# A change to a kernel

A Trainium2 kernel in raw Bass. Each change is traced through the code before it is run; then its result is given, and at the end why.

## The inputs

From the reference program:

~~~python
kernel_name = 'mk_adaln_ffn_d2_seqx_r4_35e4f6'
~~~

The reference program's inputs, by name, type and shape:

~~~text
x: float32 [8, 256, 1024]
itok_B_1_14: int32 [8]
itok_B_1_7: int32 [8]
L0_cond_weight: float32 [16, 1024, 1024]
L0_ffn_gamma: float32 [1024]
L0_ffn_beta: float32 [1024]
L0_ffn_w1: float32 [1024, 1024]
L0_ffn_b1: float32 [1024]
L0_ffn_w3: float32 [1024, 1024]
L0_ffn_b3: float32 [1024]
L1_cond_weight: float32 [1024, 1024]
L1_cond_bias: float32 [1024]
L1_cond_lora_a_weights: float32 [8, 16, 1024]
L1_cond_lora_b_weights: float32 [8, 1024, 16]
L1_cond_scaling_factors: float32 [8]
L1_ffn_W_res: float32 [16, 1024]
L1_ffn_W_pre: float32 [4, 1024]
L1_ffn_W_post: float32 [4, 1024]
L1_ffn_H_res_base: float32 [4, 4]
L1_ffn_H_pre_base: float32 [4]
L1_ffn_H_post_base: float32 [4]
L1_ffn_gate: float32 [1]
L1_ffn_W_branch: float32 [256, 256]
~~~

## The kernel

This version passes the check below. Parts that the changes do not touch are left out, as marked.

~~~python
from contextlib import ExitStack
import concourse.bass as bass
from concourse import mybir
F32 = mybir.dt.float32
F32R = mybir.dt.float32r
BF16 = mybir.dt.bfloat16
I32 = mybir.dt.int32
ALU = mybir.AluOpType
ACT = mybir.ActivationFunctionType
AX = mybir.AxisListType
P = 128
LN_EPS = 1e-5
RMS_EPS = 1.1920929e-07
QMAX = 127.0
Q_FLOOR = 1e-8
ROUND = 1.5 * 2.0 ** 23
INV_TAU = 10.0
SINKHORN = 50
def adaln_ffn(nc, x_tok, x_tr, cond_w, ids_cond, ids_lora, gamma, beta, w1, b1, w3, b3, base_w, base_w_nat,
              lora_a, lora_bt, lora_b_nat, bias_row, bias_col, scaling, head_w, head_base, gate, branch_w, out):
    NB, _, NTOK, D = x_tok.shape
    KC = D // P
    PAIRS = KC // 2
    S = NTOK * P
    NT = NB * NTOK
    H2 = D // 2
    NA, RANK = lora_bt.shape[0], lora_bt.shape[1]
    NS = 4
    C = D // NS
    NH = head_w.shape[2]
    NR = NS * NS
    LO, LZ = 2 * 32, 3 * 32
    VC = 32
    GROUP = NT // 2
    HG = GROUP // 2
    MIX = 4
    HALF = NB // 2
    TQ = P // NS
    SEL_BANK = 4
    BLK = 3
    BY_ACT = (5, 6, 7)
    AHEAD = 4
    x1_dram = nc.dram_tensor("x1_scratch", (NT, P, D), F32).ap()
    y_dram = nc.dram_tensor("y_scratch", (NT, P, D), F32).ap()
    sw_dram = nc.dram_tensor("wscale_scratch", (2, KC, P), F32).ap()
    c_dram = nc.dram_tensor("lorahead_scratch", (NA, RANK, NH), F32).ap()
    cb_dram = nc.dram_tensor("biashead_scratch", (1, NH), F32).ap()
    def wait(eng, sem, n):
        if isinstance(n, int) and n <= 0:
            return
        eng.wait_ge(sem, n)
    with ExitStack() as ctx:
        def sb_in(c, name, shape, dt):
            return c.enter_context(nc.sbuf_tensor(name, shape, dt))
        part_s = ctx.enter_context(ExitStack())
        stage = [sb_in(part_s, f"stage{i}", [P, D], F32) for i in range(2 * KC)]
        ST = len(stage)
# ... lines 58 to 63 left out
        def sb(name, shape, dt):
            return sb_in(rest, name, shape, dt)
        def sem(name):
            return ctx.enter_context(nc.semaphore(name))
        PS = ctx.enter_context(nc.psum_tensor("PS", [P, 8, H2], F32))
        T_BANK, O_BANK, LL_BANK, LG_BANK = 4, 6, 6, 7
        BOTH = KC + 4
        def stage_bank(m):
            return O_BANK if m < BOTH and m % 2 else T_BANK
# ... lines 73 to 88 left out
        def sa(name, shape, dt):
            return sb_in(part_a, name, shape, dt)
# ... lines 91 to 95 left out
        hbuf = [sa(f"hbuf{t}", [P, D], F32) for t in range(NTOK)]
        gbuf = [sa(f"gbuf{t}", [P, D], F32) for t in range(NTOK)]
        x1buf = [sa(f"x1buf{t}", [P, D], F32) for t in range(NTOK)]
        xres = sa("xres", [P, NTOK, D], F32)
        qT = [sa(f"qT{t}", [P, KC, P], BF16) for t in range(NTOK)]
        bnst = sa("bnst", [P, NTOK, 12], F32)
        lnst = sa("lnst", [P, NTOK, 12], F32)
        q2st = sa("q2st", [P, NTOK, 4], F32)
        wsc = sa("wsc", [P, 3, 2 * KC], F32)
        w24 = sa("w24", [P, KC, NH], F32)
        bcol = sa("bcol", [P, KC], F32)
        csb = sa("csb", [P, 2, NH], F32)
        part_a.close()
        estage = sb("estage", [LZ, D + NH], F32)
        es = sb("es", [P, D + NH], F32R)
        e_scale = sb("e_scale", [LZ, 1], F32)
        ls = sb("ls", [P, S], F32R)
        wbst = sb("wbst", [P, 2, C], F32)
        wb_hi = sb("wb_hi", [P, 2, C], F32R)
        wb_lo = sb("wb_lo", [P, 2, C], F32R)
        fbuf = sb("fbuf", [P, S], F32)
        a_st = sb("a_st", [P, KC, RANK], F32)
        xp = [sb(f"xp{t}", [P, C], F32) for t in range(NTOK)]
        xpT_hi = sb("xpT_hi", [P, NTOK, 2, P], F32R)
        xpT_lo = sb("xpT_lo", [P, NTOK, 2, P], F32R)
        over_w1 = sb("over_w1", [P, 334], F32)
        sq = sb("sq", [P, D], F32)
        hd = sb("hd", [P, 8, NTOK], F32)
        sm = sb("sm", [P, NTOK, 2, NS], F32)
        smr = sb("smr", [P, 3, NTOK * 2], F32)
        hp = sb("hp", [P, NT, 2, NS], F32)
        kmat = [sb(f"kmat{i}", [P, HG, NS, NS], F32) for i in range(2)]
        kmat_t = [sb(f"kmat_t{i}", [P, HG, NS, NS], F32) for i in range(2)]
        kprod = [sb(f"kprod{i}", [P, HG, NS, NS], F32) for i in range(2)]
        ksum = [sb(f"ksum{i}", [P, HG, NS], F32) for i in range(2)]
        ka = [sb(f"ka{i}", [P, HG, NS], F32) for i in range(2)]
        kb = [sb(f"kb{i}", [P, HG, NS], F32) for i in range(2)]
        hres = [sb(f"hres{g}", [P, GROUP, NS, NS], F32) for g in range(2)]
        skz = sb("skz", [P, GROUP, NS, NS], F32)
        ska = sb("ska", [P, 2, GROUP, NS], F32)
        hz = sb("hz", [P, NTOK, NH], F32)
        my = [sb(f"my{i}", [P, NS, C], F32) for i in range(MIX)]
        mr = [sb(f"mr{i}", [P, NS, C], F32) for i in range(MIX)]
        sel = sb("sel", [P, P, NS], F32)
        mask_r = sb("mask_r", [P, NS], F32)
        hsr = sb("hsr", [P, 2, 2, GROUP * NS, NS], F32)
        mask = sb("mask", [P, TQ], F32)
        br = sb("br", [P, NB, NTOK * C], F32)
        post = [sb(f"post{i}", [P, P, NS], F32) for i in range(2)]
        blk = [sb(f"blk{i}", [P, NS, TQ, NS], F32) for i in range(BLK)]
        def last_blk(i):
            return my[i % MIX][:, :, P * (i // MIX):P * (i // MIX + 1)].rearrange("p j (t q) -> p j t q", q=NS)
        hs = sb("hs", [P, NS, GROUP, NS], F32)
        rest.close()
        part_w.close()
        ny = [sb_in(ctx, f"ny{i}", [P, NS, C], F32) for i in range(GROUP)]
        nr = [sb_in(ctx, f"nr{i}", [P, NS, C], F32) for i in range(GROUP)]
        vec_ld, bias_ld, ids_ld, ones_set = sem("vec_ld"), sem("bias_ld"), sem("ids_ld"), sem("ones_set")
        id_zero, id_set = sem("id_zero"), sem("id_set")
        misc_ld, wb_split, b_set, b_ld = sem("misc_ld"), sem("wb_split"), sem("b_set"), sem("b_ld")
        st_ld = [sem(f"st_ld{i}") for i in range(ST)]
        st_max, st_inv, st_q, st_T, st_ev = sem("st_max"), sem("st_inv"), sem("st_q"), sem("st_T"), sem("st_ev")
        swst, swld = sem("swst"), sem("swld")
        v_mm, v_sb, v_T, v_hi, v_lo = sem("v_mm"), sem("v_sb"), sem("v_T"), sem("v_hi"), sem("v_lo")
        c_mm, c_sb, c_st = sem("c_mm"), sem("c_sb"), sem("c_st")
        wld = [sem(f"wld{i}") for i in range(PAIRS)]
        whi_done, wlo_done, l0_pair, l0_evac = sem("whi_done"), sem("wlo_done"), sem("l0_pair"), sem("l0_evac")
        ln_step, ln_sqrt, q1_done, q2_done = sem("ln_step"), sem("ln_sqrt"), sem("q1_done"), sem("q2_done")
        t1_done, e1_done, m1_done, o1_done = sem("t1_done"), sem("e1_done"), sem("m1_done"), sem("o1_done")
        t3_done, e3_done, m3_done, o3_done = sem("t3_done"), sem("e3_done"), sem("m3_done"), sem("o3_done")
        g_pre, g_act, g_step = sem("g_pre"), sem("g_act"), sem("g_step")
        xr_ld, xb3_done, x1_done = sem("xr_ld"), sem("xb3_done"), sem("x1_done")
        x1_st = [sem(f"x1_st{t}") for t in range(NTOK)]
        x1n_ld = [sem(f"x1n_ld{t}") for t in range(NTOK)]
        xt_done, xh_done, xl_done = sem("xt_done"), sem("xh_done"), sem("xl_done")
        a_ld, a_hi, a_lo, e_ld, e_hi, e_lo = sem("a_ld"), sem("a_hi"), sem("a_lo"), sem("e_ld"), sem("e_hi"), sem("e_lo")
        ll_done, f_done, ls_done = sem("ll_done"), sem("f_done"), sem("ls_done")
        l1_done, lg_done, y_ev, ss_done = sem("l1_done"), sem("lg_done"), sem("y_ev"), sem("ss_done")
        hd_step, hd_sqrt, hd_exp, xp_step = sem("hd_step"), sem("hd_sqrt"), sem("hd_exp"), sem("xp_step")
        xpT_done, xph_done, xpl_done, br_done = sem("xpT_done"), sem("xph_done"), sem("xpl_done"), sem("br_done")
        br_ev = sem("br_ev")
        y_st = [sem(f"y_st{t}") for t in range(NTOK)]
        sk_step, sk_exp = sem("sk_step"), sem("sk_exp")
        k_step = [sem(f"k_step{i}") for i in range(2)]
        my_ld = [sem(f"my_ld{i}") for i in range(MIX)]
        o_st = [sem(f"o_st{i}") for i in range(MIX)]
        sel_set, mask_set = sem("sel_set"), sem("mask_set")
        hs_mm, hs_step, post_done, blk_done = sem("hs_mm"), sem("hs_sb"), sem("post_done"), sem("blk_done")
        pm_done, pm_ev, nblk_done, fm_done = sem("pm_done"), sem("pm_ev"), sem("nblk_done"), sem("fm_done")
        nx_ld = [sem(f"nx_ld{i}") for i in range(GROUP)]
        ny_ld = [sem(f"ny_ld{i}") for i in range(GROUP)]
        f_add, ablk_done = sem("f_add"), sem("ablk_done")
        n_st = sem("n_st")
        b_zero = sem("b_zero")
        gate_step, gate_exp = sem("gate_step"), sem("gate_exp")
        block = ctx.enter_context(nc.Block())
        B_LOADS = 7
        NW = 2 * KC
        NST = 3 * KC
        LN_OPS = 13
        G_OPS = 3
        HD_OPS = 14
        K_OPS = 6
        SK_OPS = 12
        B_ITERS = 12
        @block.sync
        def _(sp):
            sp.dma_start(ids[0:1, 0, :], ids_cond).then_inc(ids_ld, 16)
            sp.dma_start(ids[0:1, 1, :], ids_lora).then_inc(ids_ld, 16)
            def load_w(s, pr):
                load_w_only(s, pr)
                load_x(s, pr)
            def load_x(s, pr):
                xs = x_tr[s:s + 1, :, 2 * pr:2 * pr + 2, :].rearrange("a p c n -> (a p) c n")
                sp.dma_start(x_raw[pr][:, :, :], xs).then_inc(wld[pr], 16)
            def load_w_only(s, pr):
                a = sp.value_load(ids[0:1, 0, bass.ds(s, 1)], min_val=0, max_val=cond_w.shape[0] - 1)
                if s == HALF:
                    sp.wait_ge(wlo_done, pr + 1)
                else:
                    wait(sp, l0_pair, (s - 1) * PAIRS + pr + 1)
                src = cond_w[bass.ds(a, 1), :, 2 * pr:2 * pr + 2, :].rearrange("a p c n -> (a p) c n")
                sp.dma_start(w_raw[pr][:, :, :], src).then_inc(wld[pr], 16)
            def load_base(pr):
                sp.wait_ge(l0_pair, (HALF - 1) * PAIRS + pr + 1)
                sp.dma_start(w_raw[pr][:, :, :], base_w[:, 2 * pr:2 * pr + 2, :]).then_inc(wld[pr], 16)
            def load_stage(m):
                sp.dma_start(stage[m][:, :], (w1, w3)[m // KC][m % KC]).then_inc(st_ld[m], 16)
            def load_nat(c):
                sp.wait_ge(st_T, 2 * (c + 1))
                sp.dma_start(stage[c][:, :], base_w_nat[c]).then_inc(st_ld[c], 16)
            def store_scales(w):
                sp.wait_ge(st_inv, KC * (w + 1))
                with nc.allow_non_contiguous_dma(reason="1024 scales, once"):
                    sp.dma_start(sw_dram[w].rearrange("c p -> p c"), wsc[:, 1, KC * w:KC * (w + 1)]).then_inc(swst, 16)
            def load_scales(w, v):
                sp.wait_ge(swst, 16 * (w + 1))
                sp.dma_start(vecs[:, v, :], sw_dram[w:w + 1].rearrange("w c p -> w (c p)").to_broadcast([P, D])
                             ).then_inc(swld, 16)
            def load_xres(s):
                wait(sp, x1_done, NTOK * s)
                sp.dma_start(xres[:, :, :], x_tok[bass.ds(s, 1), :, :, :].rearrange("a p t n -> (a p) t n")).then_inc(xr_ld, 16)
            def store_x1(s, t):
                sp.wait_ge(x1_done, NTOK * s + t + 1)
                sp.dma_start(x1_dram[bass.ds(NTOK * s + t, 1), :, :].rearrange("a p n -> (a p) n"),
                             x1buf[t][:, :]).then_inc(x1_st[t], 16)
            load_x(0, 0)
            load_stage(0)
            sp.wait_ge(ids_ld, 32)
            load_w_only(0, 0)
            load_stage(1)
# ... lines 247 to 279 left out
            def step_a(s):
                load_w(s + 1, 0)
                load_w(s + 1, 1)
                store_x1(s - 2, 0)
                load_w(s + 1, 2)
                store_x1(s - 2, 1)
                load_w(s + 1, 3)
                load_xres(s - 1)
# ... lines 288 to 308 left out
            def load_x1n(b, t):
                sp.wait_ge(x1_st[t], b * 16 + 16)
                wait(sp, xt_done, b * 4 + (2 * t - 2))
                sp.dma_start(x1n[t][:, :], x1_dram[bass.ds(NTOK * b + t, 1), :, :].rearrange("a p n -> (a p) n")
                             ).then_inc(x1n_ld[t], 16)
            def load_lora(b):
                a = sp.value_load(ids[0:1, 1, bass.ds(b, 1)], min_val=0, max_val=NA - 1)
                wait(sp, a_lo, b)
                sp.dma_start(a_st[:, :, :], lora_a[bass.ds(a, 1), :, :, :].rearrange("a p c r -> (a p) c r")).then_inc(a_ld, 16)
                wait(sp, e_lo, b)
                for r in (0, 32, 64):
                    sp.dma_start(estage[r:r + RANK, 0:D], lora_bt[bass.ds(a, 1), :, :].rearrange("a r n -> (a r) n")).then_inc(e_ld, 16)
                    sp.dma_start(estage[r:r + RANK, D:D + NH], c_dram[bass.ds(a, 1), :, :].rearrange("a r n -> (a r) n")).then_inc(e_ld, 16)
                    sp.dma_start(e_scale[r:r + RANK, :], scaling[bass.ds(a, 1), :].to_broadcast([RANK, 1])).then_inc(e_ld, 16)
            def store_y(b):
                for t in range(NTOK):
                    sp.wait_ge(xp_step, 8 * b + 7 + t)
                    sp.dma_start(y_dram[bass.ds(NTOK * b + t, 1), :, :].rearrange("a p n -> (a p) n"), y[t][:, :]
                                 ).then_inc(y_st[t], 16)
            def step_b(b, first=False, last=False):
                if not first:
                    store_y(b - 1)
                if not last:
                    for t in range(NTOK):
                        load_x1n(b + 1, t)
                    load_lora(b + 1)
# ... lines 335 to 344 left out
                load_x1n(1, t)
            sp.wait_ge(b_set, 1)
            for r in (RANK, 32 + RANK, 64 + RANK):
                sp.dma_start(estage[r:r + 1, 0:D], bias_row).then_inc(b_ld, 16)
                sp.dma_start(estage[r:r + 1, D:D + NH], cb_dram).then_inc(b_ld, 16)
            sp.dma_start(wbst[:, :, :], branch_w).then_inc(b_ld, 16)
            load_lora(0)
            store_x1(NB - 1, 0)
            store_x1(NB - 1, 1)
            load_lora(1)
            for b in range(1, NB - 1):
                step_b(b)
            step_b(NB - 1, last=True)
            def streams(a):
                return a.rearrange("(j t) (r c) -> (t r) j c", j=NS, r=NS)
            def load_mix(j):
                i = j % MIX
                sp.dma_start(my[i][:, :, :], streams(y_dram[j])).then_inc(my_ld[i], 16)
                sp.dma_start(mr[i][:, :, :], streams(x1_dram[j])).then_inc(my_ld[i], 16)
            def load_last_x(i):
                sp.dma_start(nr[i][:, :, :], streams(x1_dram[GROUP + i])).then_inc(nx_ld[i], 16)
            def load_last_y(i):
                sp.dma_start(ny[i][:, :, :], streams(y_dram[GROUP + i])).then_inc(ny_ld[i], 16)
            for t in range(NTOK):
                sp.wait_ge(y_st[t], 16 * (NB - 1))
            sp.wait_ge(wlo_done, PAIRS)
            for j in range(MIX):
                load_mix(j)
            sp.wait_ge(l1_done, 4 * NB)
            for i in range(GROUP):
                load_last_x(i)
            store_y(NB - 1)
            for i in range(GROUP - NTOK):
                load_last_y(i)
            for t in range(NTOK):
                sp.wait_ge(y_st[t], 16 * NB)
            for i in range(GROUP - NTOK, GROUP):
                load_last_y(i)
            for j in range(GROUP):
                sp.wait_ge(pm_ev, AHEAD + j + 1)
                sp.dma_start(streams(out[j]), mr[j % MIX][:, :, :]).then_inc(o_st[j % MIX], 16)
                if j + MIX < GROUP:
                    sp.wait_ge(o_st[j % MIX], 16 * (j // MIX + 1))
                    load_mix(j + MIX)
            for i in range(GROUP):
                sp.wait_ge(f_add, i + 1)
                sp.dma_start(streams(out[GROUP + i]), nr[i][:, :, :]).then_inc(n_st, 16)
            for i in range(MIX):
                sp.wait_ge(o_st[i], GROUP // MIX * 16)
            sp.wait_ge(n_st, 16 * GROUP)
        @block.gpsimd
        def _(pool):
            nc.gpsimd.memset(ident[:, :], 0.0).then_inc(id_zero, 1)
            pool.wait_ge(id_zero, 1)
            nc.gpsimd.affine_select(out=ident[:, :], in_=ident[:, :], compare_op=ALU.not_equal, fill=1.0,
                                    base=0, pattern=[[-1, P]], channel_multiplier=1).then_inc(id_set, 1)
            def split_lo(pr):
                pool.wait_ge(whi_done, pr + 1)
                nc.gpsimd.tensor_tensor(w_lo[pr][:, :, :], w_raw[pr][:, :, :], w_hi[pr][:, :, :],
                                        ALU.subtract).then_inc(wlo_done, 1)
            def add_b3(s):
                pool.wait_ge(xr_ld, 16 * (s + 1))
                for t in range(NTOK):
                    nc.gpsimd.tensor_tensor(xres[:, t, :], xres[:, t, :], vecs[:, V_B3, :], ALU.add).then_inc(xb3_done, 1)
            pool.wait_ge(bias_ld, 16 * 2)
            for s in range(HALF - 2):
                add_b3(s)
            split_lo(0)
            split_lo(1)
            add_b3(HALF - 2)
            split_lo(2)
            split_lo(3)
            for s in range(HALF - 1, NB):
                add_b3(s)
            def lora_lo(b):
                pool.wait_ge(a_hi, b + 1)
                nc.gpsimd.tensor_tensor(av_lo[:, :, 0:RANK], a_st[:, :, :], av_hi[:, :, 0:RANK],
                                        ALU.subtract).then_inc(a_lo, 1)
            pool.wait_ge(l0_pair, PAIRS * NB)
            pool.wait_ge(m1_done, 4 * NB)
            nc.gpsimd.memset(estage[:, :], 0.0)
            nc.gpsimd.memset(e_scale[:, :], 1.0)
            nc.gpsimd.memset(es[:, :].bitcast(F32), 0.0)
            nc.gpsimd.memset(ls[:, :].bitcast(F32), 0.0).then_inc(b_zero, 1)
            pool.wait_ge(b_zero, 1)
            nc.gpsimd.memset(ls[0:32, :].bitcast(F32), 1.0)
            nc.gpsimd.memset(ls[32:64, :].bitcast(F32), 1.0).then_inc(b_set, 1)
            for b in range(NB):
                lora_lo(b)
        @block.scalar
        def _(act):
            def split_hi(pr):
                act.wait_ge(wld[pr], 32 * HALF + 16)
                nc.scalar.activation(w_hi[pr][:, :, :], w_raw[pr][:, :, :], ACT.Copy).then_inc(whi_done, 1)
            def evac_stage(m):
                wq = (w1q, w3q)[m // KC]
                for h in range(2):
                    act.wait_ge(st_T, 2 * m + h + 1)
                    nc.scalar.activation(wq[:, 4 * h:4 * h + 4, (m % KC) * P:(m % KC + 1) * P],
                                         PS[:, stage_bank(m) + h, :].rearrange("p (c n) -> p c n", c=4),
                                         ACT.Identity, bias=round_c[:, 1:2]).then_inc(st_ev, 1)
            def evac_l0(s, t):
                act.wait_ge(l0_pair, PAIRS * (s + 1))
                wait(act, t1_done, 4 * (s - 1) + 2 * t + 2)
                nc.scalar.activation(hbuf[t][:, :].rearrange("p (b n) -> p b n", b=2), PS[:, 2 * t:2 * t + 2, :],
                                     ACT.Copy).then_inc(l0_evac, 1)
            def ln_root(s, t):
                j = NTOK * s + t
                act.wait_ge(ln_step, LN_OPS * j + 4)
                nc.scalar.activation(lnst[:, t, 3:4], lnst[:, t, 2:3], ACT.Sqrt).then_inc(ln_sqrt, 1)
            def quant1(s, t):
                act.wait_ge(ln_step, LN_OPS * (NTOK * s + t + 1))
                nc.scalar.activation(hbuf[t][:, :], hbuf[t][:, :], ACT.Identity, bias=round_c[:, 0:1],
                                     scale=lnst[:, t, 9:10]).then_inc(q1_done, 1)
            def gelu(s, t):
                act.wait_ge(g_pre, NTOK * s + t + 1)
                nc.scalar.activation(gbuf[t][:, :], gbuf[t][:, :], ACT.Gelu).then_inc(g_act, 1)
            def quant2(s, t):
                act.wait_ge(g_step, G_OPS * (NTOK * s + t + 1))
                nc.scalar.activation(gbuf[t][:, :], gbuf[t][:, :], ACT.Identity, bias=round_c[:, 0:1],
                                     scale=q2st[:, t, 2:3]).then_inc(q2_done, 1)
            def evac_T(s, t, which):
                done, ev = (t1_done, e1_done) if which == 1 else (t3_done, e3_done)
                if which == 1:
                    wait(act, m3_done, 4 * (s - 1) + 2 * t + 2)
                else:
                    act.wait_ge(m1_done, 4 * s + 2 * t + 2)
                for h in range(2):
                    act.wait_ge(done, 4 * s + 2 * t + h + 1)
                    nc.scalar.activation(qT[t][:, 4 * h:4 * h + 4, :],
                                         PS[:, T_BANK + h, :].rearrange("p (c n) -> p c n", c=4),
                                         ACT.Identity, bias=round_c[:, 1:2]).then_inc(ev, 1)
            act.wait_ge(ones_set, 1)
            nc.scalar.activation(lnst[:, 0, 11:12], round_c[:, 0:1], ACT.Identity, bias=round_c[:, 1:2])
            for m in range(KC):
                evac_stage(m)
                if m == 3:
                    for v, src in ((V_GAMMA, gamma), (V_BETA, beta)):
                        act.dma_start(vecs[:, v, :], src.to_broadcast([P, D])).then_inc(vec_ld, 16)
                    act.dma_start(hbase[:, :], head_base.to_broadcast([P, NH])).then_inc(misc_ld, 16)
                    act.dma_start(gate_c[:, 0:1], gate.to_broadcast([P, 1])).then_inc(misc_ld, 16)
                if m == 5:
                    for v, src in ((V_B1, b1), (V_B3, b3)):
                        act.dma_start(vecs[:, v, :], src.to_broadcast([P, D])).then_inc(bias_ld, 16)
            evac_l0(0, 0)
            evac_l0(0, 1)
            evac_stage(KC)
            evac_stage(KC + 1)
            ln_root(0, 0)
            ln_root(0, 1)
            evac_stage(KC + 2)
            evac_stage(KC + 3)
            quant1(0, 0)
            evac_T(0, 0, 1)
            quant1(0, 1)
            gelu(0, 0)
            evac_T(0, 1, 1)
            quant2(0, 0)
            evac_stage(KC + 4)
            evac_stage(KC + 5)
            gelu(0, 1)
            quant2(0, 1)
            evac_l0(1, 0)
            evac_l0(1, 1)
# ... lines 509 to 513 left out
            def composites_1():
                act.wait_ge(v_mm, KC)
                nc.scalar.activation(vsb[0:NH, :].rearrange("p (b n) -> p b n", b=2), PS[0:NH, O_BANK:O_BANK + 2, :],
                                     ACT.Copy).then_inc(v_sb, 1)
            def composites_2():
                act.wait_ge(c_mm, 2)
                nc.scalar.activation(csb[:, 0, :], PS[:, O_BANK, 0:NH], ACT.Copy).then_inc(c_sb, 1)
                nc.scalar.activation(csb[0:1, 1, :], PS[0:1, O_BANK, NH:2 * NH], ACT.Copy).then_inc(c_sb, 1)
                act.wait_ge(v_T, 1)
                act.wait_ge(ones_set, 2)
                nc.scalar.activation(av_hi[:, :, VC:VC + NH], PS[:, O_BANK + 1, 0:KC * NH].rearrange("p (c n) -> p c n", c=KC),
                                     ACT.Copy).then_inc(v_hi, 1)
            def evac_xT(b, t):
                for h in range(2):
                    act.wait_ge(xt_done, 4 * b + 2 * t + h + 1)
                    wait(act, l1_done, 4 * (b - 1) + 2 * t + 2)
                    nc.scalar.activation(xT_hi[:, 4 * h:4 * h + 4, t * P:(t + 1) * P],
                                         PS[:, T_BANK + h, :].rearrange("p (c n) -> p c n", c=4), ACT.Copy).then_inc(xh_done, 1)
            def step_a(s):
                if s == 3:
                    composites_1()
                ln_root(s - 1, 0)
                evac_T(s - 2, 0, 3)
                if s == HALF:
                    split_hi(2)
                quant1(s - 1, 0)
                if s == 3:
                    composites_2()
                ln_root(s - 1, 1)
                evac_T(s - 2, 1, 3)
                quant1(s - 1, 1)
                if s == HALF:
                    split_hi(3)
                evac_T(s - 1, 0, 1)
                if s == HALF - 1:
                    split_hi(0)
                evac_T(s - 1, 1, 1)
                gelu(s - 1, 0)
                quant2(s - 1, 0)
                if s == HALF - 1:
                    split_hi(1)
                evac_l0(s, 0)
                if s == NB - 1:
                    evac_xT(0, 0)
                evac_l0(s, 1)
                if s == NB - 1:
                    evac_xT(0, 1)
                    return
                gelu(s - 1, 1)
                quant2(s - 1, 1)
            for s in range(2, NB):
                step_a(s)
            def lora_hi(b):
                act.wait_ge(a_ld, 16 * (b + 1))
                wait(act, ll_done, b)
                nc.scalar.activation(av_hi[:, :, 0:RANK], a_st[:, :, :], ACT.Copy).then_inc(a_hi, 1)
            def stack_hi(b):
                act.wait_ge(e_ld, 16 * 9 * (b + 1))
                wait(act, l1_done, 4 * b)
                wait(act, lg_done, b)
                nc.scalar.activation(es[0:LZ, :], estage[:, :], ACT.Copy, scale=e_scale[:, 0:1]).then_inc(e_hi, 1)
            def evac_ll(b):
                act.wait_ge(ll_done, b + 1)
                nc.scalar.activation(fbuf[:, :], PS[:, LL_BANK, 0:S], ACT.Copy)
                nc.scalar.activation(ls[0:RANK, :], PS[0:RANK, LL_BANK, 0:S], ACT.Copy)
                nc.scalar.activation(ls[32:32 + RANK, :], PS[0:RANK, LL_BANK, 0:S], ACT.Copy).then_inc(f_done, 1)
            def evac_y(b, t):
                for h in range(2):
                    act.wait_ge(l1_done, 4 * b + 2 * t + h + 1)
                    wait(act, y_st[t], 16 * b)
                    nc.scalar.activation(y[t][:, h * H2:(h + 1) * H2], PS[:, 2 * t + h, :], ACT.Copy).then_inc(y_ev, 1)
            def square(b, t):
                act.wait_ge(y_ev, 4 * b + 2 * t + 2)
                nc.scalar.activation(sq[:, :], y[t][:, :], ACT.Square, accum_out=hd[:, 0, t:t + 1]).then_inc(ss_done, 1)
            def head_root(b):
                act.wait_ge(hd_step, HD_OPS * b + 1)
                nc.scalar.activation(hd[:, 2, :], hd[:, 1, :], ACT.Sqrt).then_inc(hd_sqrt, 1)
            def head_exp(b):
                act.wait_ge(hd_step, HD_OPS * b + 11)
                nc.scalar.activation(hp[:, NTOK * b:NTOK * (b + 1), :, :], sm[:, :, :, :], ACT.Exp).then_inc(hd_exp, 1)
            def evac_branch(b):
                act.wait_ge(br_done, b + 1)
                nc.scalar.activation(br[:, b, :], PS[:, LL_BANK, 0:NTOK * C], ACT.Copy).then_inc(br_ev, 1)
            def selectors():
                for r in range(NS):
                    ins = nc.scalar.activation(sel[:, :, r], ident[:, :], ACT.Copy)
                ins.then_inc(sel_set, 1)
            def evac_xp(b):
                act.wait_ge(xpT_done, b + 1)
                wait(act, br_done, b)
                nc.scalar.activation(xpT_hi[:, :, :, :], PS[:, LG_BANK, :].rearrange("p (t c n) -> p t c n", t=NTOK, c=2),
                                     ACT.Copy).then_inc(xph_done, 1)
# ... lines 606 to 642 left out
            def exponentials(g):
                act.wait_ge(sk_step, SK_OPS * g + 2)
                nc.scalar.activation(hres[g][:, :, :, :], skz[:, :, :, :], ACT.Exp, scale=INV_TAU).then_inc(sk_exp, 1)
                act.wait_ge(sk_step, SK_OPS * g + 3)
                nc.scalar.activation(ska[:, 1], ska[:, 0], ACT.Ln).then_inc(sk_exp, 1)
                act.wait_ge(sk_step, SK_OPS * g + 6)
                nc.scalar.activation(hres[g][:, :, :, :], hres[g][:, :, :, :], ACT.Exp).then_inc(sk_exp, 1)
# ... lines 650 to 659 left out
            def post_block(n, tile):
                wait(act, pm_done, n - 1)
                for q in range(NS):
                    ins = nc.scalar.activation(post[n % 2][:, :, q], ident[:, :], ACT.Copy, scale=hp[:, tile, 1, q:q + 1])
                ins.then_inc(post_done, 1)
            def mix_block(k):
                wait(act, pm_done, AHEAD + k - BLK + 1)
                for j in range(NS):
                    for q in range(NS):
                        ins = nc.scalar.activation(blk[k % BLK][:, j, :, q], mask[:, :], ACT.Copy, scale=hs[:, j, k, q:q + 1])
                ins.then_inc(blk_done, 1)
            def evac_mix(n, to):
                act.wait_ge(pm_done, n + 1)
                b = 2 * (n % 2)
                nc.scalar.activation(to[:, :, :].rearrange("p (b j) c -> p b (j c)", b=2), PS[:, b:b + 2, :],
                                     ACT.Copy).then_inc(pm_ev, 1)
# ... lines 676 to 703 left out
        def _(pe):
            pe.wait_ge(id_set, 1)
            def l0(s, pr):
                pe.wait_ge(wld[pr], 32 * s + 32 + (16 if s >= HALF else 0))
                if pr == 0:
                    wait(pe, l0_evac, NTOK * s)
                for c in range(2):
                    for t in range(NTOK):
                        for h in range(2):
                            mm = pe.matmul(PS[:, 2 * t + h, :], x_raw[pr][:, c, t * P:(t + 1) * P],
                                           w_raw[pr][:, c, h * H2:(h + 1) * H2],
                                           start=(pr == 0 and c == 0), stop=(pr == PAIRS - 1 and c == 1))
                mm.then_inc(l0_pair, 1)
            def stage_T(m):
                pe.wait_ge(st_q, m + 1)
                for h in range(2):
                    if m < BOTH:
                        wait(pe, st_ev, 2 * (m - 2) + h + 1)
                    elif m == BOTH:
                        pe.wait_ge(e1_done, 2 + h + 1)
# ... lines 724 to 729 left out
            def t_bank_free(s, t, which, h):
# ... lines 731 to 738 left out
                elif which == 1:
                    wait(pe, e3_done, 4 * (s - 1) + 2 + h + 1)
                else:
                    pe.wait_ge(e1_done, 4 * s + 2 + h + 1)
            def o_bank_free(s, t, which, h):
                if t == 1:
                    pe.wait_ge(o1_done if which == 1 else o3_done, 4 * s + h + 1)
                elif which == 1 and s == 0:
                    pe.wait_ge(st_ev, 2 * (BOTH - 1) + h + 1)
                elif which == 1:
                    wait(pe, o3_done, 4 * (s - 1) + 2 + h + 1)
                else:
                    pe.wait_ge(o1_done, 4 * s + 2 + h + 1)
            def transposes(s, t, which):
                q, done, src = (q1_done, t1_done, hbuf) if which == 1 else (q2_done, t3_done, gbuf)
                pe.wait_ge(q, NTOK * s + t + 1)
                for h in range(2):
                    t_bank_free(s, t, which, h)
                    for c in range(4):
                        tr = pe.transpose(PS[:, T_BANK + h, c * P:(c + 1) * P],
                                          src[t][:, (4 * h + c) * P:(4 * h + c + 1) * P], ident[:, :])
                    tr.then_inc(done, 1)
            def product(s, t, which):
                ev, done, wq = (e1_done, m1_done, w1q) if which == 1 else (e3_done, m3_done, w3q)
                pe.wait_ge(ev, 4 * s + 2 * t + 2)
                for h in range(2):
                    o_bank_free(s, t, which, h)
                    for c in range(KC):
                        mm = pe.matmul(PS[:, O_BANK + h, :], qT[t][:, c, :], wq[:, c, h * H2:(h + 1) * H2],
                                       start=(c == 0), stop=(c == KC - 1))
                    mm.then_inc(done, 1)
# ... lines 770 to 789 left out
            def composites_1():
                pe.wait_ge(misc_ld, 5 * 16)
                pe.wait_ge(o1_done, 4 * 2)
                for c in range(KC):
                    pe.wait_ge(st_ld[c], 16 * 2)
                    for h in range(2):
                        mm = pe.matmul(PS[0:NH, O_BANK + h, :], w24[:, c, :], stage[c][:, h * H2:(h + 1) * H2],
                                       start=(c == 0), stop=(c == KC - 1))
                    mm.then_inc(v_mm, 1)
# ... lines 799 to 811 left out
            def step_a(s):
                transposes(s - 2, 0, 3)
                l0(s, 0)
                if s == 3:
                    composites_2()
                    l0(s, 1)
                    pe.wait_ge(c_sb, 2)
                    pe.wait_ge(v_lo, 1)
                product(s - 2, 0, 3)
                transposes(s - 2, 1, 3)
                if s != 3:
                    l0(s, 1)
                product(s - 2, 1, 3)
                transposes(s - 1, 0, 1)
                l0(s, 2)
                product(s - 1, 0, 1)
                transposes(s - 1, 1, 1)
                l0(s, 3)
                if s == NB - 1:
                    x_transposes(0, 0)
                product(s - 1, 1, 1)
                if s == 2:
                    composites_1()
# ... lines 835 to 847 left out
            def low_and_heads(b):
                pe.wait_ge(xl_done, 4 * b + 4)
                pe.wait_ge(a_lo, b + 1)
                if isinstance(b, int) and b == 0:
                    pe.wait_ge(o3_done, 4 * NB)
# ... lines 853 to 859 left out
            def base(b, t, h, part=range(KC)):
                if isinstance(b, int) and b == 0:
                    pe.wait_ge(l0_evac, NTOK * (NB - 1) + t + 1)
                else:
                    pe.wait_ge(y_ev, b * 4 + (2 * t + h - 3))
                pe.wait_ge(xl_done, 4 * b + 2 * t + 2)
                for c in part:
                    for xx, ws in ((xT_hi, w_hi), (xT_hi, w_lo), (xT_lo, w_hi)):
                        pe.matmul(PS[:, 2 * t + h, :], xx[:, c, t * P:(t + 1) * P],
                                  ws[c // 2][:, c % 2, h * H2:(h + 1) * H2],
                                  start=(c == 0 and xx is xT_hi and ws is w_hi), stop=False)
            def low_rank(b, t, h):
                pe.wait_ge(ls_done, b + 1)
                pe.wait_ge(e_lo, b + 1)
                pe.matmul(PS[:, 2 * t + h, :], ls[:, t * P:(t + 1) * P], es[:, h * H2:(h + 1) * H2],
                          start=False, stop=True).then_inc(l1_done, 1)
            def heads(b):
                wait(pe, xpl_done, b)
                for t in range(NTOK):
                    pe.matmul(PS[:, LG_BANK, t * NH:(t + 1) * NH], fbuf[:, t * P:(t + 1) * P], ident[:, VC:VC + NH],
                              start=True, stop=False)
                    mm = pe.matmul(PS[:, LG_BANK, t * NH:(t + 1) * NH], ls[:, t * P:(t + 1) * P], es[:, D:D + NH],
                                   start=False, stop=True)
                mm.then_inc(lg_done, 1)
            def branch_transposes(b):
                for t in range(NTOK):
                    pe.wait_ge(xp_step, 8 * b + 7 + t)
                    for c in range(2):
                        tr = pe.transpose(PS[:, LG_BANK, (2 * t + c) * P:(2 * t + c + 1) * P], xp[t][:, c * P:(c + 1) * P],
                                          ident[:, :])
                tr.then_inc(xpT_done, 1)
            def branch(b):
                pe.wait_ge(wb_split, 2)
                pe.wait_ge(xpl_done, b + 1)
                for t in range(NTOK):
                    for c in range(2):
                        for xx, ws in ((xpT_hi, wb_hi), (xpT_hi, wb_lo), (xpT_lo, wb_hi)):
                            mm = pe.matmul(PS[:, LL_BANK, t * C:(t + 1) * C], xx[:, t, c, :], ws[:, c, :],
                                           start=(c == 0 and xx is xpT_hi and ws is wb_hi), stop=(c == 1 and xx is xpT_lo))
                mm.then_inc(br_done, 1)
# ... lines 900 to 953 left out
            def region(n, j):
                b = 2 * (n % 2)
                return PS[:, b + j // 2, (j % 2) * C:(j % 2 + 1) * C]
# ... lines 957 to 972 left out
            def mix_part(n, k):
                pe.wait_ge(blk_done, k + 1)
                for j in range(NS):
                    mm = pe.matmul(region(n, j), blk[k % BLK][:, j, :, :].rearrange("p t q -> p (t q)"), my[k % MIX][:, j, :],
                                   start=False, stop=(j % 2 == 1))
                mm.then_inc(pm_done, 1)
# ... lines 979 to 1024 left out
        def _(dve):
# ... lines 1026 to 1045 left out
            def centre(s, t):
# ... lines 1047 to 1054 left out
                dve.wait_ge(ln_step, k + 3)
                nc.vector.tensor_scalar(lnst[:, t, 2:3], lnst[:, t, 1:2], LN_EPS, None, ALU.add).then_inc(ln_step, 1)
                nc.vector.scalar_tensor_tensor(out=h[:, :], in0=h[:, :], scalar=lnst[:, t, 0:1], in1=vecs[:, V_GAMMA, :],
                                               op0=ALU.subtract, op1=ALU.mult).then_inc(ln_step, 1)
            def normalise(s, t):
                k = LN_OPS * (NTOK * s + t)
# ... lines 1061 to 1068 left out
                dve.wait_ge(ln_step, k + 8)
                nc.vector.tensor_scalar(lnst[:, t, 6:7], lnst[:, t, 5:6], lnst[:, t, 4:5], None, ALU.mult).then_inc(ln_step, 1)
                dve.wait_ge(ln_step, k + 9)
                nc.vector.scalar_tensor_tensor(out=h[:, :], in0=h[:, :], scalar=lnst[:, t, 6:7], in1=vecs[:, V_BETA, :],
# ... lines 1073 to 1080 left out
            def layer_norm(s, t):
                centre(s, t)
                normalise(s, t)
            def scale_w1(s, t):
                j = NTOK * s + t
                g = gbuf[t]
                wait(dve, t3_done, 4 * (s - 1) + 2 * t + 2)
                for h in range(2):
                    dve.wait_ge(m1_done, 2 * j + h + 1)
# ... lines 1090 to 1092 left out
                dve.wait_ge(o1_done, 2 * j + 2)
                nc.vector.tensor_tensor(g[:, :], g[:, :], vecs[:, V_B1, :], ALU.add).then_inc(g_pre, 1)
            def range_w1(s, t):
                j = NTOK * s + t
                g = gbuf[t]
                dve.wait_ge(g_act, j + 1)
                nc.vector.tensor_reduce(q2st[:, t, 0:1], g[:, :], AX.X, ALU.max, apply_absolute_value=True).then_inc(g_step, 1)
                dve.wait_ge(g_step, G_OPS * j + 1)
                nc.vector.tensor_scalar(q2st[:, t, 1:2], q2st[:, t, 0:1], 1.0 / QMAX, Q_FLOOR,
                                        ALU.mult, ALU.max).then_inc(g_step, 1)
                dve.wait_ge(g_step, G_OPS * j + 2)
                nc.vector.reciprocal(q2st[:, t, 2:3], q2st[:, t, 1:2]).then_inc(g_step, 1)
            def finish_w1(s, t):
                scale_w1(s, t)
                range_w1(s, t)
            def finish_w3(s, t):
                j = NTOK * s + t
                wait(dve, x1_st[t], 16 * s)
                for h in range(2):
                    dve.wait_ge(m3_done, 2 * j + h + 1)
                    nc.vector.scalar_tensor_tensor(out=x1buf[t][:, h * H2:(h + 1) * H2], in0=PS[:, O_BANK + h, :],
                                                   scalar=q2st[:, t, 1:2], in1=vecs[:, V_SW3, h * H2:(h + 1) * H2],
                                                   op0=ALU.mult, op1=ALU.mult).then_inc(o3_done, 1)
                dve.wait_ge(o3_done, 2 * j + 2)
                dve.wait_ge(xb3_done, j + 1)
                nc.vector.tensor_tensor(x1buf[t][:, :], x1buf[t][:, :], xres[:, t, :], ALU.add).then_inc(x1_done, 1)
            for m in range(0, KC, 2):
                quantise_stage(m)
            quantise_stage(KC)
            quantise_stage(KC + 2)
            dve.wait_ge(vec_ld, 16 * 2)
            layer_norm(0, 0)
            layer_norm(0, 1)
            quantise_stage(KC + 4)
            dve.wait_ge(bias_ld, 16 * 2)
            dve.wait_ge(swld, 16)
            scale_w1(0, 0)
            range_w1(0, 0)
            quantise_stage(KC + 6)
            finish_w1(0, 1)
            dve.wait_ge(misc_ld, 2 * 16)
            nc.vector.tensor_scalar(gate_c[:, 1:2], gate_c[:, 0:1], -1.0, None, ALU.mult).then_inc(gate_step, 1)
            def gate_rest():
                dve.wait_ge(gate_exp, 1)
                nc.vector.tensor_scalar(gate_c[:, 1:2], gate_c[:, 2:3], 1.0, None, ALU.add).then_inc(gate_step, 1)
                dve.wait_ge(gate_step, 2)
                nc.vector.reciprocal(gate_c[:, 2:3], gate_c[:, 1:2]).then_inc(gate_step, 1)
                dve.wait_ge(gate_step, 3)
                nc.vector.tensor_scalar(gate_c[:, 3:4], gate_c[:, 2:3], -1.0, 1.0, ALU.mult, ALU.add).then_inc(gate_step, 1)
                dve.wait_ge(gate_step, 4)
            def composites():
                dve.wait_ge(v_hi, 1)
                nc.vector.tensor_tensor(av_lo[:, :, VC:VC + NH], PS[:, O_BANK + 1, 0:KC * NH].rearrange("p (c n) -> p c n", c=KC),
                                        av_hi[:, :, VC:VC + NH], ALU.subtract).then_inc(v_lo, 1)
            def lo_xT(b, t):
                for h in range(2):
                    dve.wait_ge(xh_done, 4 * b + 2 * t + h + 1)
                    nc.vector.tensor_tensor(xT_lo[:, 4 * h:4 * h + 4, t * P:(t + 1) * P],
                                            PS[:, T_BANK + h, :].rearrange("p (c n) -> p c n", c=4),
                                            xT_hi[:, 4 * h:4 * h + 4, t * P:(t + 1) * P], ALU.subtract).then_inc(xl_done, 1)
            def step_a(s):
                layer_norm(s - 1, 0)
                if s == 2:
                    dve.wait_ge(swld, 32)
                if s == 3:
                    composites()
                finish_w3(s - 2, 0)
                layer_norm(s - 1, 1)
                finish_w3(s - 2, 1)
                finish_w1(s - 1, 0)
                if s < NB - 1:
                    finish_w1(s - 1, 1)
            for s in range(2, NB):
                step_a(s)
            def lo_stacks(b):
                dve.wait_ge(e_hi, b + 1)
                nc.vector.scalar_tensor_tensor(out=es[32:64, :], in0=estage[32:64, :], scalar=e_scale[32:64, 0:1],
                                               in1=es[32:64, :], op0=ALU.mult, op1=ALU.subtract).then_inc(e_lo, 1)
                dve.wait_ge(f_done, b + 1)
                nc.vector.tensor_tensor(ls[LO:LO + RANK, :], PS[0:RANK, LL_BANK, 0:S], ls[0:RANK, :],
                                        ALU.subtract).then_inc(ls_done, 1)
            def softmaxes(b):
                k = HD_OPS * b
                n = [0]
                def link(ins):
                    n[0] += 1
                    ins.then_inc(hd_step, 1)
                    dve.wait_ge(hd_step, k + n[0])
                dve.wait_ge(ss_done, NTOK * (b + 1))
                nc.vector.tensor_scalar(hd[:, 1, :], hd[:, 0, :], 1.0 / D, RMS_EPS, ALU.mult, ALU.add).then_inc(hd_step, 1)
                n[0] += 1
                dve.wait_ge(hd_sqrt, b + 1)
                link(nc.vector.reciprocal(hd[:, 3, :], hd[:, 2, :]))
                link(nc.vector.tensor_tensor(hd[:, 4, :], hd[:, 3, :], hd[:, 3, :], ALU.mult))
                link(nc.vector.tensor_tensor(hd[:, 4, :], hd[:, 4, :], hd[:, 1, :], ALU.mult))
                link(nc.vector.tensor_scalar(hd[:, 4, :], hd[:, 4, :], -0.5, 1.5, ALU.mult, ALU.add))
                link(nc.vector.tensor_tensor(hd[:, 5, :], hd[:, 4, :], hd[:, 3, :], ALU.mult))
                dve.wait_ge(lg_done, b + 1)
                for t in range(NTOK):
                    nc.vector.scalar_tensor_tensor(out=hz[:, t, :], in0=PS[:, LG_BANK, t * NH:(t + 1) * NH],
                                                   scalar=hd[:, 5, t:t + 1], in1=hbase[:, :],
                                                   op0=ALU.mult, op1=ALU.add).then_inc(hd_step, 1)
                n[0] += 2
                dve.wait_ge(hd_step, k + n[0])
                hl = hz[:, :, NR:NH].rearrange("p t (k i) -> p t k i", k=2)
                nc.vector.tensor_copy(zall[:, NTOK * b:NTOK * (b + 1), :], hz[:, :, :]).then_inc(hd_step, 1)
                n[0] += 1
                link(nc.vector.tensor_reduce(smr[:, 0, :].rearrange("p (t k) -> p t k", t=NTOK), hl, AX.X, ALU.max))
                nc.vector.tensor_tensor(sm[:, :, :, :], hl, smr[:, 0, :].rearrange("p (t k i) -> p t k i", t=NTOK, i=1)
                                        .to_broadcast([P, NTOK, 2, NS]), ALU.subtract).then_inc(hd_step, 1)
                n[0] += 1
                assert n[0] == 11
                dve.wait_ge(hd_exp, b + 1)
                hb = hp[:, NTOK * b:NTOK * (b + 1), :, :]
                link(nc.vector.tensor_reduce(smr[:, 1, :].rearrange("p (t k) -> p t k", t=NTOK), hb, AX.X, ALU.add))
                link(nc.vector.reciprocal(smr[:, 2, :], smr[:, 1, :]))
                link(nc.vector.tensor_tensor(hb, hb, smr[:, 2, :].rearrange("p (t k i) -> p t k i", t=NTOK, i=1)
                                             .to_broadcast([P, NTOK, 2, NS]), ALU.mult))
                assert n[0] == HD_OPS
            def gather_first(b):
                wait(dve, xpT_done, b)
                for t in range(NTOK):
                    nc.vector.tensor_scalar(xp[t][:, :], y[t][:, 0:C], hp[:, NTOK * b + t, 0, 0:1], None, ALU.mult).then_inc(xp_step, 1)
            def gather_next(b, r):
                for t in range(NTOK):
                    dve.wait_ge(xp_step, 8 * b + 2 * r + t - 1)
                    nc.vector.scalar_tensor_tensor(out=xp[t][:, :], in0=y[t][:, r * C:(r + 1) * C],
                                                   scalar=hp[:, NTOK * b + t, 0, r:r + 1], in1=xp[t][:, :],
                                                   op0=ALU.mult, op1=ALU.add).then_inc(xp_step, 1)
            def gather(b):
                gather_first(b)
                for r in range(1, NS):
                    gather_next(b, r)
            def lo_xp(b):
                dve.wait_ge(xph_done, b + 1)
                nc.vector.tensor_tensor(xpT_lo[:, :, :, :], PS[:, LG_BANK, :].rearrange("p (t c n) -> p t c n", t=NTOK, c=2),
                                        xpT_hi[:, :, :, :], ALU.subtract).then_inc(xpl_done, 1)
            lo_xT(0, 0)
            centre(NB - 1, 0)
            lo_xT(0, 1)
            scale_w1(NB - 2, 1)
            normalise(NB - 1, 0)
            range_w1(NB - 2, 1)
            finish_w3(NB - 2, 0)
            centre(NB - 1, 1)
            finish_w3(NB - 2, 1)
            normalise(NB - 1, 1)
            scale_w1(NB - 1, 0)
            range_w1(NB - 1, 0)
            scale_w1(NB - 1, 1)
            range_w1(NB - 1, 1)
            finish_w3(NB - 1, 0)
            finish_w3(NB - 1, 1)
            dve.wait_ge(wb_split, 1)
            nc.vector.tensor_tensor(wb_lo[:, :, :], wbst[:, :, :], wb_hi[:, :, :], ALU.subtract).then_inc(wb_split, 1)
            def rows(v, n):
                return v.rearrange("p t (i o) -> p t i o", o=1).to_broadcast([P, n, NS, NS])
            def cols(v, n):
                return v.rearrange("p t (o j) -> p t o j", o=1).to_broadcast([P, n, NS, NS])
            chain = [slice(i * HG, (i + 1) * HG) for i in range(2)]
            def sk_link(ins, n):
                ins.then_inc(sk_step, 1)
                dve.wait_ge(sk_step, n)
            def sinkhorn_start(g):
# ... lines 1257 to 1259 left out
                sk_link(nc.vector.tensor_reduce(ska[:, 0], z, AX.X, ALU.max), k + 1)
                sk_link(nc.vector.tensor_tensor(skz[:, :, :, :], z, rows(ska[:, 0], GROUP), ALU.subtract), k + 2)
                if g == 1:
                    gather_first(NB - 1)
# ... lines 1264 to 1268 left out
                sk_link(nc.vector.scalar_tensor_tensor(out=skz[:, :, :, :], in0=skz[:, :, :, :], scalar=INV_TAU,
                                                       in1=rows(ska[:, 1], GROUP), op0=ALU.mult, op1=ALU.subtract), k + 4)
                sk_link(nc.vector.tensor_reduce(ska[:, 0], skz[:, :, :, :].rearrange("p t i j -> p t j i"), AX.X, ALU.max), k + 5)
                sk_link(nc.vector.tensor_tensor(hr[:, :, :, :], skz[:, :, :, :], cols(ska[:, 0], GROUP), ALU.subtract), k + 6)
                if g == 1:
                    gather_next(NB - 1, 2)
# ... lines 1275 to 1299 left out
            def iterations(g, it, n):
                for u in range(n):
                    half(it * K_OPS + (g * K0 + K_OPS * u + 3), True)
                    half(it * K_OPS + (g * K0 + K_OPS * u + 6), False)
            def sinkhorn_finish(g):
# ... lines 1305 to 1314 left out
                dve.wait_ge(sk_step, k + 10)
                sk_link(nc.vector.tensor_scalar(hr[:, :, :, :], hr[:, :, :, :], gate_c[:, 2:3], None, ALU.mult), k + 11)
                diag = hr[:, :, :, :].rearrange("p t i j -> p t (i j)")[:, :, 0:NR:NS + 1]
                nc.vector.tensor_scalar(diag, diag, gate_c[:, 3:4], None, ALU.add).then_inc(sk_step, 1)
            def step_b(b, first=False, last=False, sink=False):
                def share(i):
                    if sink:
                        n = B_ITERS // 4
                        iterations(0, (b - NB // 2) * B_ITERS + i * n, n)
# ... lines 1324 to 1372 left out
            def last_block(i):
                nc.vector.tensor_tensor(last_blk(i)[:, :, :, :],
                                        mask[:, :].rearrange("p (a t o) -> p a t o", a=1, o=1).to_broadcast([P, NS, TQ, NS]),
                                        hs[:, :, i, :].rearrange("p j (o q) -> p j o q", o=1).to_broadcast([P, NS, TQ, NS]), ALU.mult).then_inc(nblk_done, 1)
            def last_add(i):
                dve.wait_ge(fm_done, i + 1)
                nc.vector.tensor_tensor(nr[i][:, :, :].rearrange("p (b j) c -> p b (j c)", b=2),
                                        PS[:, 2 * (i % 2):2 * (i % 2) + 2, :],
                                        nr[i][:, :, :].rearrange("p (b j) c -> p b (j c)", b=2), ALU.add).then_inc(f_add, 1)
# ... lines 1382 to 1390 left out
_OUT = (16, 128, 1024)
def kernel(**inputs):
# ... lines 1393 to 1395 left out
    I = {k: np.asarray(v) for k, v in inputs.items()}
    def blocks(a):
        a = a.reshape(*a.shape[:-2], a.shape[-2] // P, P, a.shape[-1])
        return np.swapaxes(a, -3, -2)
# ... lines 1400 to 1432 left out
    for name in list(arrays):
        arrays[name] = np.ascontiguousarray(arrays[name])
        args[name] = nc.dram_tensor(f"{name}_dram", arrays[name].shape, mybir.dt.from_np(arrays[name].dtype),
                                    kind="ExternalInput").ap()
    args["out"] = nc.dram_tensor("out_dram", _OUT, F32, kind="ExternalOutput").ap()
# ... lines 1438 to 1441 left out
~~~

## The check

Each version is built for the chip and then run in the instruction-level simulator with its race detector on. The run must end, and the outputs must be finite and agree with the reference within bounds. A version can fail by a data race, a semaphore race, a deadlock, NaN or inf, wrong values, a read of memory that it has not written, or a refusal by the build. The simulator fills memory that was never written with NaN and refuses most reads of bytes that still belong to an earlier tile. The race detector takes semaphore waits and drains, with what follows from them, as order. Queue order serves between TensorE's matmuls and transposes, except in the row-tile case below; on another engine it does not order a compute instruction's write after an earlier compute instruction's read, whatever the distance. It also counts as data races, when nothing orders them, two engines on one PSUM bank and 32-partition quadrant, reads included; two matmuls from different row tiles of one tiling mode into one bank and quadrant; and two Pool instructions in which different Q7 cores both read or both write the same 16 partitions, the cores being counted from each operand's start partition. A wait on an engine's compute instruction covers its earlier compute instructions. Most reads of SBUF or PSUM bytes last written under another tensor's name are refused, padding included.

## Change 1, to the kernel above

~~~diff
--- before.py
+++ after.py
@@ -168,7 +168,7 @@
         x1_st = [sem(f"x1_st{t}") for t in range(NTOK)]
         x1n_ld = [sem(f"x1n_ld{t}") for t in range(NTOK)]
         xt_done, xh_done, xl_done = sem("xt_done"), sem("xh_done"), sem("xl_done")
-        a_ld, a_hi, a_lo, e_ld, e_hi, e_lo = sem("a_ld"), sem("a_hi"), sem("a_lo"), sem("e_ld"), sem("e_hi"), sem("e_lo")
+        a_ld, a_hi, a_lo, e_ld, e_hi, e_scaled, e_lo = sem("a_ld"), sem("a_hi"), sem("a_lo"), sem("e_ld"), sem("e_hi"), sem("e_scaled"), sem("e_lo")
         ll_done, f_done, ls_done = sem("ll_done"), sem("f_done"), sem("ls_done")
         l1_done, lg_done, y_ev, ss_done = sem("l1_done"), sem("lg_done"), sem("y_ev"), sem("ss_done")
         hd_step, hd_sqrt, hd_exp, xp_step = sem("hd_step"), sem("hd_sqrt"), sem("hd_exp"), sem("xp_step")
@@ -429,8 +429,16 @@
             pool.wait_ge(b_zero, 1)
             nc.gpsimd.memset(ls[0:32, :].bitcast(F32), 1.0)
             nc.gpsimd.memset(ls[32:64, :].bitcast(F32), 1.0).then_inc(b_set, 1)
+            def stack_lo(b):
+                pool.wait_ge(e_hi, b + 1)
+                nc.gpsimd.tensor_scalar(estage[32:64, :], estage[32:64, :], e_scale[32:64, 0:1], None, ALU.mult).then_inc(e_scaled, 1)
+                pool.wait_ge(e_scaled, b + 1)
+                nc.gpsimd.tensor_tensor(es[32:64, :], estage[32:64, :], es[32:64, :], ALU.subtract).then_inc(e_lo, 1)
+            lora_lo(0)
             for b in range(NB):
-                lora_lo(b)
+                stack_lo(b)
+                if b + 1 < NB:
+                    lora_lo(b + 1)
         @block.scalar
         def _(act):
             def split_hi(pr):
@@ -1165,9 +1173,6 @@
             for s in range(2, NB):
                 step_a(s)
             def lo_stacks(b):
-                dve.wait_ge(e_hi, b + 1)
-                nc.vector.scalar_tensor_tensor(out=es[32:64, :], in0=estage[32:64, :], scalar=e_scale[32:64, 0:1],
-                                               in1=es[32:64, :], op0=ALU.mult, op1=ALU.subtract).then_inc(e_lo, 1)
                 dve.wait_ge(f_done, b + 1)
                 nc.vector.tensor_tensor(ls[LO:LO + RANK, :], PS[0:RANK, LL_BANK, 0:S], ls[0:RANK, :],
                                         ALU.subtract).then_inc(ls_done, 1)
~~~

### Trace

1. The hunks, in order.
- Hunk 1 adds the semaphore `e_scaled`.
- Hunk 2 adds `stack_lo(b)` on Pool: wait `e_hi >= b+1`, in-place `tensor_scalar` on `estage[32:64, :]` with pointer scalar `e_scale[32:64, 0:1]` (increments `e_scaled`), wait `e_scaled >= b+1`, `tensor_tensor` writing `es[32:64, :]` (F32R) from `estage` and `es` (increments `e_lo`). The Pool order becomes `lora_lo(0)`, `stack_lo(0)`, `lora_lo(1)`, `stack_lo(1)`, and so on.
- Hunk 3 removes from DVE `lo_stacks` the wait on `e_hi` and the `scalar_tensor_tensor` that incremented `e_lo`.

2. Numbers. `_OUT = (16, 128, 1024)` gives NT = 16, D = 1024. `hbuf`/`2 * t + h` banks use NTOK = 2, so NB = 8. NH = NR + 2·NS = 24, so `estage` is [96, 1048] and `es` is [128, 1048]. No tile is added, and only one more semaphore.

3. Legality. Both new instructions have SBUF operands only, so the Pool ban on PSUM is not touched. All operands start at partition 32 and cover 32 partitions. Is an F32R output and input on Pool accepted? `lora_lo` and `split_lo` write `av_lo` and `w_lo` from Pool by the same `tensor_tensor` subtract, but their declarations are among the lines left out. The Trainium skill does not say whether GpSimd may write float32r or take a pointer scalar. No printed line shows a refusal; a small doubt stays.

4. Values. Before: `es[32:64] = estage·e_scale − es`, one instruction. After: `estage = estage·e_scale`, then `es = estage − es`. The product is fp32 in both. Does the in-place scaling compound over trips? `load_lora(b)` rewrites rows 32..32+RANK of `estage` in columns 0:D and D:D+NH on every trip, so those rows start fresh. Row 32+RANK holds the bias, loaded once; its `e_scale` row keeps the memset 1.0, since `load_lora` writes only `e_scale[r:r + RANK, :]`. The remaining rows are 0·1.0. Trips 0, 4 and 7 therefore compute the earlier values.

5. Order around `estage` and `es`.
- ACT `stack_hi(b)` reads `estage[:, :]` and writes `es[0:LZ]`, incrementing `e_hi`; Pool waits `e_hi >= b+1` before overwriting `estage[32:64]`. This also carries the `e_ld >= 144(b+1)` wait for the DMA data and `e_scale`.
- The second Pool instruction reads what the first wrote, behind `pool.wait_ge(e_scaled, b + 1)`.
- SP `wait(sp, e_lo, b)` holds the next loads until the Pool's read of `estage` is complete.
- `stack_hi(b+1)` waits on `e_ld`, whose DMAs follow `e_lo >= b+1`; its write of `es` follows Pool's.
- PE `low_rank` waits `e_lo >= b+1`. `heads` reads only after it if the PE `step_b` order says so; that order is left out, and `e_lo` counts as before: 1 at b = 0, 8 at b = 7.
These data dependences all close.

6. Deadlock? Pool: `lora_lo(0)` needs `a_hi >= 1`; `stack_lo(0)` needs `e_hi >= 1`; `lora_lo(1)` needs `a_hi >= 2`. SP `load_lora(1)` waits `a_lo >= 1`, loads `a_st`, waits `e_lo >= 1`. `stack_hi(b)` needs `e_ld`, `l1_done >= 4b`, `lg_done >= b`; none needs `a_lo >= b+2`, since `low_and_heads(b')` needs `a_lo >= b'+1` and `low_rank(b-1)` belongs to the earlier trip. `a_lo(b+1)` now comes after `e_hi(b)`. A cycle would need ACT's `stack_hi(b)` to stand behind something requiring `ll_done >= b+2`; the ACT and PE call orders are left out, so the printed lines show no cycle.

7. Removed DVE wait. `dve.wait_ge(e_hi, b + 1)` goes. The rest of `lo_stacks` reads `PS[0:RANK, LL_BANK]` and `ls[0:RANK]` behind `f_done >= b+1`, and writes `ls[LO:LO+RANK]`. The earlier PE read of `ls` (`low_rank(b-1)`, `heads(b-1)`) was covered through `stack_hi`'s waits on `l1_done`, `lg_done`. ACT's `evac_ll(b)` itself writes `ls[0:RANK]` and `fbuf`, which those matmuls read, so it must already follow them, and `f_done` passes that order on to DVE.

8. Pool neighbours and Q7 cores. The check counts as a race two unordered Pool instructions in which different cores both read, or both write, the same 16 partitions, cores counted from each operand's start partition. It does not require the same bytes as worded. The Trainium skill, GPSIMD Engine Reference, states that consecutive Pool instructions are no barrier between cores: a core starts the next instruction when its own share is done.
- `lora_lo`: operands start at partition 0, so partitions 32–47 go to core 2 and 48–63 to core 3.
- `stack_lo`: operands start at partition 32, so partitions 32–47 go to core 0 and 48–63 to core 1.
Different cores read and write partitions 32–63. The passing code shows the guard for such a case: `pool.wait_ge(b_zero, 1)` sits between the full-width memsets and `memset(ls[32:64])`.

9. Is `lora_lo(0)` ordered before `stack_lo(0)`? Pool never waits on `a_lo`. The order must come through `e_hi >= 1`: `stack_hi(0)` waits `e_ld >= 144` (its other waits are 0 and dropped), and `load_lora(0)` has `wait(sp, a_lo, 0)` dropped. Only an earlier ACT wait, such as `ll_done >= 1` in `evac_ll(0)` placed ahead of `stack_hi(0)`, would supply it; that order is left out. For later trips, `e_ld(b)` follows `wait(sp, a_lo, b)`, which covers `lora_lo(b-1)` only. This pair is open but unproven.

10. Is the `tensor_tensor` of `stack_lo(b)` ordered before `lora_lo(b+1)`? Pool waits on `e_scaled`, never on `e_lo`. `lora_lo(b+1)` waits `a_hi >= b+2`. ACT `lora_hi(b+1)` waits `a_ld >= 16(b+2)` and `ll_done >= b+1`.
- In `load_lora(b+1)` the `a_st` DMA is issued after `wait(sp, a_lo, b+1)` and before `wait(sp, e_lo, b+1)`. SP has by then seen only `e_lo >= b`. For b = 0 it has seen nothing of `e_lo`.
- `ll_done >= b+1` comes from `low_and_heads(b)`, whose result feeds `ls_done`, so it precedes `low_rank(b)`, the PE's only printed wait on `e_lo >= b+1`.
- ACT would learn `e_lo >= b+1` through `l1_done` in `evac_y(b)`, `evac_xT(b+1)` or `stack_hi(b+1)`, only if one stands before `lora_hi(b+1)`. That order is unprinted.
The printed lines give no order from the subtract at start 32 to `lora_lo(1)` at start 0; cores 0–1 and 2–3 both read and write partitions 32–63.

11. Weighing. Values, counts and the byte-level dependences close, and no cycle or refusal shows. The open fault is the Q7 rule: two adjacent pairs per trip (`lora_lo(b)` to `stack_lo(b)`, and `stack_lo(b)` to `lora_lo(b+1)`) with different start partitions and no Pool wait on `a_lo` or `e_lo`. Both would need unseen ACT ordering to close; one open pair at b = 0 suffices. The detector should report a data race on the first trip; a build refusal over F32R on Pool ranks lower, and a pass would need a byte-wise reading of the rule.

Verdict before the run: it fails with a data race (chance of passing: 36 in 100).

### Result

The version failed with a data race.

~~~text
RaceCondition: Serialization hazard (Pool instruction with Q7 core 2 reading SBUF partitions 32-47 then Pool instruction with Q7 core 0 reading SBUF partitions 32-47): the earlier instruction is Pool instruction #34 and engine Pool is only synchronized with Pool instructions through #33 when the current instruction issues; two Q7 cores both reading, or both writing, the same 16 SBUF partitions at the same time can corrupt data and hang the Pool engine (seen on trn2 hardware). Make the Pool engine wait for the earlier instruction's completion before it issues the current one.
Earlier instruction:
I-1172 :  PL TensorTensor wait:S[a_hi]>=1 out=[dt.float32r@av_lo_set:[[1024, 128], [128, 8], [1, 16]]] in=[dt.float32@a_st_set:[[128, 128], [1, 128]], dt.float32r@av_hi_set:[[1024, 128], [128, 8], [1, 16]]] op=AluOpType.subtract  update:S[a_lo]++1
Current instruction:
I-1174 :  PL TensorScalarPtr wait:S[e_hi]>=1 out=[dt.float32@estage_set+33536:[[1048, 32], [1, 1048]]] in=[dt.float32@estage_set+33536:[[1048, 32], [1, 1048]], dt.float32@e_scale_set+32:[[1, 32], [1, 1]]] op0=AluOpType.mult reverse0=False op1=AluOpType.bypass reverse1=False apply_transpose=False is_tensor_scalar_addr=False is_scalar_tensor_tensor=False is_tensor_tensor_scan=False negate_second_output=False  update:S[e_scaled]++1
~~~

## Trying a fix

Step 9 found this pair. Pool #34, I-1172, is `lora_lo(0)`, whose core 2 reads partitions 32-47; I-1174 is `tensor_scalar` in `stack_lo(0)`, whose core 0 reads them. Pool is synchronized only through #33. Step 10's return pair, into `lora_lo(b + 1)`, needs the same cure.

~~~diff
--- before.py
+++ after.py
@@ -431,4 +431,5 @@
             nc.gpsimd.memset(ls[32:64, :].bitcast(F32), 1.0).then_inc(b_set, 1)
             def stack_lo(b):
+                pool.wait_ge(a_lo, b + 1)
                 pool.wait_ge(e_hi, b + 1)
                 nc.gpsimd.tensor_scalar(estage[32:64, :], estage[32:64, :], e_scale[32:64, 0:1], None, ALU.mult).then_inc(e_scaled, 1)
@@ -439,4 +440,5 @@
                 stack_lo(b)
                 if b + 1 < NB:
+                    pool.wait_ge(e_lo, b + 1)
                     lora_lo(b + 1)
         @block.scalar
~~~

`a_lo >= b + 1` completes `lora_lo(b)` before `stack_lo(b)` issues, and `e_lo >= b + 1` completes the subtract before `lora_lo(b + 1)`. Both counts come from earlier Pool instructions, so neither wait needs anything later, and no semaphore or tile is added. A hidden race through the left-out ACT, PE or DVE orders, where the old `e_lo` also carried DVE progress, is the remaining risk. A pass is likely. Chance of passing: 87 in 100.

The patched version passed the check.

The run confirms that the two waits close the reported pair and bring no deadlock or second fault in the simulator; the patched version was not run on a chip. `pool.wait_ge(a_lo, b + 1)` cures that pair with a true completion wait. `pool.wait_ge(e_lo, b + 1)` was not tested alone, so "needs the same cure" is unproven. The patch gives up overlap between the two helpers' neighbouring instructions and keeps the whole move to Pool.

## Why change 1 failed

The rule comes from the check and its message: where different Q7 cores both read, or both write, the same 16 partitions in two Pool instructions, the later one must be ordered after the completion of the earlier one, even in different tensors. Before the change every `lora_lo` started at partition 0, so the cores matched. The message reports corruption and Pool hangs seen on trn2 hardware, so on a chip this version could corrupt data or hang Pool; it was not run on one.

The trace in hindsight. The forecast of a data race was right. Step 8 decided it by its mapping of partitions to cores; step 9 named the reported pair but left it open on ACT's left-out order, and the message settles that nothing ordered it. Step 10's pair stays unsettled: the patched version orders it with `pool.wait_ge(e_lo, b + 1)`, but no run shows whether ACT's left-out order already did. Step 11's words that a pass would need a byte-wise reading of the rule were too strong: an ACT order that closed both pairs would have let the version pass under the rule as worded. Step 3's doubts are settled for the build: `av_lo` and `av_hi` are float32r, and the F32R subtract and the pointer scalar build on Pool. Steps 3, 5, 6, 7, 9 and 10 rested partly on left-out lines; the pass shows that the values and the removed `e_hi` wait hold in the simulator.

To carry over. When work is moved onto Pool with operands starting at another partition than those of other Pool instructions, find the pairs in which different Q7 cores both read, or both write, the same 16 partitions. Check that the later instruction of each pair is ordered after the completion of the earlier one, by a wait on its semaphore, by a wait on something that follows from it or by an explicit drain between them, even where the two touch different tensors.
